# A change to a kernel

A Trainium2 kernel in raw Bass. Each change is traced through the code before it is run; then its result is given, and at the end why.

## The inputs

The reference program's inputs, by name, type and shape:

~~~text
L0_attn_x: float32 [2, 2048, 2048]
L0_attn_A_log: float32 [2048, 16]
L0_attn_D: float32 [2048]
L0_attn_x_proj_w: float32 [96, 2048]
L0_attn_dt_proj_w: float32 [2048, 64]
L0_attn_dt_proj_b: float32 [2048]
L0_ffn_W_res: float32 [16, 2048]
L0_ffn_W_pre: float32 [4, 2048]
L0_ffn_W_post: float32 [4, 2048]
L0_ffn_H_res_base: float32 [4, 4]
L0_ffn_H_pre_base: float32 [4]
L0_ffn_H_post_base: float32 [4]
L0_ffn_gate: float32 [1]
L0_ffn_W_branch: float32 [512, 512]
~~~

## The kernel

This version passes the check below. Parts that the changes do not touch are left out, as marked.

~~~python
from contextlib import ExitStack
import concourse.bass as bass
from concourse import mybir
F32 = mybir.dt.float32
ALU = mybir.AluOpType
ACT = mybir.ActivationFunctionType
AX = mybir.AxisListType
P = 128
BATCH, SEQ, D = 2, 2048, 2048
TOKENS = BATCH * SEQ
STREAMS = 4
W = D // STREAMS
KB = W // P
DT = D // P
TPR = P // STREAMS
Q = 4
GT = Q * TPR
G = 8
R = G * Q
BLOCKS = TOKENS // (G * GT)
GH = 2 * G
HALVES = TOKENS // (GH * GT)
RING = 4
S = 16
RANK = 64
NP = RANK + 2 * S
NL = 24
T = 512
CHUNKS = TOKENS // T
CPB = SEQ // T
LN_EPS = 1e-5
RMS_EPS = 1.1920929e-07
TAU_INV = 10.0
ITERS_PER_ABSORB = 7
ABSORBS = 7
ASKS = 6 + 2 * ABSORBS
STEPS = 22 + (6 * ITERS_PER_ABSORB - 1) * ABSORBS
EXP_AND_LN = "natural_log_exp_and_others"
ONE, TWO = 1, 2
C_IDENT = 0
C_HALF = C_IDENT + P
C_SEL = C_HALF + 8
C_STREAM = C_SEL + Q * P
C_TOKEN = C_STREAM + STREAMS
C_COLS = C_TOKEN + TPR
class Memory:
    def __init__(self, nc, ctx, tag):
        self.nc, self.ctx, self.tag = nc, ctx, tag
    def sb(self, name, shape):
        return self.ctx.enter_context(self.nc.sbuf_tensor(f"{self.tag}_{name}", shape, F32))
    def ps(self, name, shape):
        return self.ctx.enter_context(self.nc.psum_tensor(f"{self.tag}_{name}", shape, F32))
def signals(nc, ctx, tag, names, pairs=("stored",)):
    s = {n: ctx.enter_context(nc.semaphore(f"{tag}_{n}")) for n in names}
    for n in pairs:
        s[n] = [ctx.enter_context(nc.semaphore(f"{tag}_{n}{h}")) for h in range(2)]
    return s
class Chain:
    def __init__(self, eng, sem, base):
        self.eng, self.sem, self.base, self.steps = eng, sem, base, 0
    def done(self, ins):
        ins.then_inc(self.sem, 1)
        self.steps += 1
    def wait(self):
        self.eng.wait_ge(self.sem, self.base + self.steps)
    def then(self, ins):
        self.done(ins)
        self.wait()
def bcast(ap, shape):
    return ap.broadcast_to(shape)
def row_statistics(nc, e, m, s, rows, b, rms):
    V = nc.vector
# ... lines 73 to 121 left out
def normalise(nc, m, tile, r):
    return nc.scalar.activation(tile, tile, ACT.Identity, scale=m.row[:, 1, bass.ds(r, 1)],
                                bias=m.row[:, 2, bass.ds(r, 1)])
# ... lines 125 to 127 left out
    def load(n, h):
        sp.wait_ge(s["loaded"][h], (n // 2 + 1) * 16)
        sp.dma_start(rows[:, bass.ds((n % (2 * G)) * Q, Q), :],
                     rows_of(src, n)).then_inc(s["loaded"][h], 16)
# ... lines 132 to 138 left out
def rows_of(x, n):
    return x[bass.ts(n, Q * P), :].rearrange("(q p) c -> p q c", p=P)
# ... lines 141 to 148 left out
        m.sb(n, [P, 8]) for n in ("sum8", "var8", "ve", "msq", "pow1", "pow2", "t8"))
# ... lines 150 to 153 left out
def pool_roots(nc, e, m, s, b, rms):
    e.wait_ge(s["ve"], (b * 2 if rms else b) + 1)
    nc.gpsimd.tensor_tensor(m.pow1[:, :], m.ve[:, :], m.minus_half, ALU.pow).then_inc(s["pow"], 1)
    if rms:
        e.wait_ge(s["ve"], b * 2 + 2)
        nc.gpsimd.tensor_tensor(m.pow2[:, :], m.msq[:, :], m.minus_half, ALU.pow).then_inc(s["pow"], 1)
def ffn_program(nc, tag, s, src, dst, consts, w_logit, base, gate, w_branch):
    with ExitStack() as ctx:
        m = Memory(nc, ctx, tag)
        V, A, PE, POOL = nc.vector, nc.scalar, nc.tensor, nc.gpsimd
        const = m.sb("const", [P, C_COLS])
        ident = const[:, C_IDENT:C_IDENT + P]
# ... lines 166 to 203 left out
        def _(sp):
            sp.dma_start(const[:, :], consts).then_inc(s["const"], 16)
            sp.dma_start(wl[:, :, :], w_logit).then_inc(s["weights"], 16)
            sp.dma_start(wb[:, :, :], w_branch).then_inc(s["weights"], 16)
            sp.dma_start(base_b[:, :], base.partition_broadcast(P)).then_inc(s["weights"], 16)
            sp.dma_start(gate_b[:, :], gate.partition_broadcast(P)).then_inc(s["weights"], 16)
            load_groups(sp, s, xh, src)
            def load_again(n, h):
                sp.wait_ge(s["again"][h], (n // 2 + 1) * 16)
                sp.dma_start(ring[:, bass.ds((n % RING) * Q, Q), :],
                             rows_of(src, n)).then_inc(s["again"][h], 16)
            for h in range(2):
                sp.sem_inc(s["again"][h], 16)
            sp.wait_ge(s["logits"], TWO + HALVES * GH)
            for n in range(RING):
                load_again(n, n % 2)
            with sp.Fori(RING // 2, GH // 2, 1) as i:
                for h in range(2):
                    sp.wait_ge(s["stored"][h], (i - RING // 2) * 16 + 32)
                    load_again(i * 2 + h, h)
        def slot_rows(n):
            return (ring, (n % RING) * Q) if n < GH else (xh, (n - GH) * Q)
        @block.gpsimd
        def _(pool):
            pool.wait_ge(s["const"], 16)
            with pool.Fori(0, BLOCKS, 1) as b:
                pool_roots(nc, pool, m, s, b, True)
            def build_pre(n, h, half):
                pool.wait_ge(s["coef"], half + 1)
                pool.wait_ge(s["xp_full"], n + 1)
                POOL.tensor_tensor(
                    pre_blk[:, h, :, :], bcast(token_mask.unsqueeze(1), [P, Q, TPR]),
                    bcast(m5[:, :, bass.ds(n, 1), 4], [P, Q, TPR]), ALU.mult).then_inc(s["pre_blk"], 1)
            def build_mix(n, h):
                pool.wait_ge(s["blk_free"], n + 1)
                for q in range(Q):
                    POOL.tensor_tensor(
                        mix_blk[:, h, q, :, :], bcast(token_mask.unsqueeze(2), [P, TPR, 4]),
                        bcast(m5[:, q, bass.ds(n, 1), 0:4], [P, TPR, 4]),
                        ALU.mult).then_inc(s["mix_blk"], 1)
                POOL.tensor_tensor(
                    post_blk[:, h, :, :], bcast(ident.unsqueeze(2), [P, P, 4]),
                    bcast(h_post[:, bass.ds(n, 1), :], [P, P, 4]), ALU.mult).then_inc(s["post_blk"], 1)
            build_pre(0, 0, 0)
            for half in range(HALVES):
                with pool.Fori(half * GH // 2, (half + 1) * GH // 2 - 1, 1) as i:
                    for h in range(2):
                        build_pre(i * 2 + h + 1, 1 - h, half)
                        build_mix(i * 2 + h, h)
                end = (half + 1) * GH
                build_pre(end - 1, 1, half)
                build_mix(end - 2, 0)
                build_mix(end - 1, 1)
                if half + 1 < HALVES:
                    build_pre(end, 0, half + 1)
# ... lines 259 to 283 left out
            def coefficients_to_rows(half):
                pe.wait_ge(s["h5"], half + 1)
                for q in range(Q):
                    pe.wait_ge(s["rp_free"], half * Q + q + 1)
                    PE.matmul(rp[:, :], sel[:, q, :], h5[:, :, :, :].rearrange("p g i j -> p (g i j)"),
                              start=True, stop=True).then_inc(s["rp_full"], 1)
            def mix(half):
                def pre_mix(n):
                    rows, r = slot_rows(n)
                    if half == 0:
                        pe.wait_ge(s["norm_again"], n * Q + Q)
                    pe.wait_ge(s["pre_blk"], n + 1)
                    pe.wait_ge(s["xpT_in"], n + 1)
                    for k in range(KB):
                        for q in range(Q):
                            mm = PE.matmul(xp[:, k * GT + q * TPR:k * GT + (q + 1) * TPR],
                                           rows[:, r + q, k * P:(k + 1) * P], pre_blk[:, n % 2, q, :],
                                           start=True, stop=True)
                    mm.then_inc(s["xp_full"], 1)
                def branch(n):
                    pe.wait_ge(s["xpT_in"], ONE + n + 1)
                    pe.wait_ge(s["y_in"], n + 1)
                    for k in range(KB):
                        mm = PE.matmul(yp[:, :], xpT[:, k * GT:(k + 1) * GT], wb[:, k, :],
                                       start=(k == 0), stop=(k == KB - 1))
                    mm.then_inc(s["y_full"], 1)
# ... lines 310 to 346 left out
            act.sem_inc(s["y_in"], ONE)
# ... lines 348 to 351 left out
            def transposed(n, h):
                act.wait_ge(s["logits"], n + 1)
                for k in range(KB):
                    act.wait_ge(s["tp_full"], n * KB + k + 1)
                    A.activation(xT[:, h, k::KB, :],
                                 tp[k][:, :].rearrange("p (n j) -> p j n", j=STREAMS),
                                 ACT.Copy).then_inc(s["xT_in"], 1)
            def logits_in(n):
                act.wait_ge(s["logits"], TWO + n + 1)
                A.activation(lg[:, bass.ds(n, 1), :], lp[:, :].unsqueeze(1), ACT.Copy).then_inc(s["lg_in"], 1)
            def normalise_group(n):
                act.wait_ge(s["row"], n // G + 1)
                for q in range(Q):
                    normalise(nc, m, xh[:, bass.ds((n % GH) * Q + q, 1), :], n * Q + q).then_inc(s["norm"], 1)
# ... lines 366 to 378 left out
            def normalise_again(n, h):
                act.wait_ge(s["again"][h], 16 + (n // 2 + 1) * 16)
                for q in range(Q):
                    normalise(nc, m, ring[:, bass.ds((n % RING) * Q + q, 1), :],
                              n * Q + q).then_inc(s["norm_again"], 1)
            def softmax_functions(half):
                for i, (out, in_, f) in enumerate(
                        [(hp[:, :, :], hp[:, :, :], ACT.Exp)]
                        + [(tmp[:, :, :], z[:, :, :], ACT.Exp), (sm[:, :, :], sm[:, :, :], ACT.Ln)] * 2
                        + [(pr[:, :, :], z[:, :, :], ACT.Exp)]):
                    act.wait_ge(s["ask"], half * ASKS + i + 1)
                    A.activation(out, in_, f).then_inc(s["given"], 1)
            def absorb_functions(half, a):
                act.wait_ge(s["ask"], half * ASKS + 6 + a * 2 + 1)
                A.activation(luv[:, :, :, :], uv[:, :, :, :], ACT.Ln).then_inc(s["given"], 1)
                act.wait_ge(s["ask"], half * ASKS + 6 + a * 2 + 2)
                A.activation(pr[:, :, :], z[:, :, :], ACT.Exp).then_inc(s["given"], 1)
            def pre_mixed(n):
                act.wait_ge(s["xp_full"], TWO + n + 1)
                act.wait_ge(s["y_full"], n + 1)
                A.activation(xpT[:, :], xp[:, :], ACT.Copy).then_inc(s["xpT_in"], 1)
            def branched(n, h):
                act.wait_ge(s["y_full"], ONE + n + 1)
                A.activation(y_sb[:, h, :], yp[:, :], ACT.Copy).then_inc(s["y_in"], 1)
# ... lines 403 to 468 left out
            def by_row(t):
                return t[:, :, :].rearrange("p g (i j) -> p g i j", i=4)
            def by_col(t):
                return t[:, :, :].rearrange("p g (i j) -> p g j i", i=4)
            def over(v):
                return bcast(v.unsqueeze(3), g4)
# ... lines 475 to 478 left out
                def ask(ins):
                    nonlocal asked
                    ins.then_inc(s["ask"], 1)
                    asked += 1
                    dve.wait_ge(s["given"], half * ASKS + asked)
# ... lines 484 to 563 left out
FFN_SIGNALS = ["const", "weights", "coef", "blk_free", "pre_blk", "mix_blk", "post_blk", "norm", "norm_again",
# ... lines 565 to 567 left out
def project_program(nc, tag, s, src, normed, projected, consts, w_proj):
    with ExitStack() as ctx:
        m = Memory(nc, ctx, tag)
        V, A, PE = nc.vector, nc.scalar, nc.tensor
        const = m.sb("const", [P, C_SEL])
        ident = const[:, C_IDENT:C_IDENT + P]
# ... lines 574 to 577 left out
        CG = T // GT
# ... lines 579 to 583 left out
        FOUR = len(tp)
        @block.sync
        def _(sp):
            sp.dma_start(const[:, :], consts[:, 0:C_SEL]).then_inc(s["const"], 16)
            sp.dma_start(wp[:, :, :], w_proj).then_inc(s["weights"], 16)
            load_groups(sp, s, xh, src)
        @block.gpsimd
        def _(pool):
            pool.wait_ge(s["const"], 16)
            with pool.Fori(0, BLOCKS, 1) as b:
                pool_roots(nc, pool, m, s, b, False)
        @block.vector
        def _(dve):
            dve.wait_ge(s["const"], 16)
            with dve.Fori(0, BLOCKS, 1) as b:
                row_statistics(nc, dve, m, s, xh, b, False)
        @block.tensor
        def _(pe):
            pe.wait_ge(s["const"], 16)
            pe.wait_ge(s["weights"], 16)
            for b in range(BLOCKS):
                for g in range(G):
                    n = b * G + g
                    pe.wait_ge(s["norm"], n * Q + Q)
                    for k in range(KB):
                        pe.wait_ge(s["xT_in"], n * KB + k + 1)
                        for q in range(Q):
                            mm = PE.transpose(tp[k][:, q * P:(q + 1) * P],
                                              xh[:, (b % 2) * R + g * Q + q, k * P:(k + 1) * P], ident)
                        mm.then_inc(s["tp_full"], 1)
                    if g % CG == CG - 1:
                        c = n // CG
                        pe.wait_ge(s["xT_in"], FOUR + (n + 1) * KB)
                        pe.wait_ge(s["proj_in"], c + 1)
                        for d in range(DT):
                            mm = PE.matmul(pp[c % 2][:, :], wp[:, d, :], xT[:, d, c % 2, :],
                                           start=(d == 0), stop=(d == DT - 1))
                        mm.then_inc(s["proj_full"], 1)
        @block.scalar
        def _(act):
            act.sem_inc(s["xT_in"], FOUR)
            act.sem_inc(s["proj_in"], TWO)
            act.sem_inc(s["stored"][0], 16)
            act.sem_inc(s["stored"][0], 16)
            act.sem_inc(s["stored"][1], 16)
            def normalise_group(n):
                act.wait_ge(s["row"], n // G + 1)
                for q in range(Q):
                    normalise(nc, m, xh[:, bass.ds((n % (2 * G)) * Q + q, 1), :],
                              n * Q + q).then_inc(s["norm"], 1)
            with act.Fori(0, BLOCKS, 1) as b:
                normalise_group(b * G)
                normalise_group(b * G + 1)
                for h in range(2):
                    c = b * 2 + h
                    for g in range(CG):
                        n = c * CG + g
                        if h * CG + g + 2 < G:
                            normalise_group(n + 2)
                        for k in range(KB):
                            act.wait_ge(s["tp_full"], n * KB + k + 1)
                            if g == 0 and k == 0:
                                act.wait_ge(s["stored"][0], (c + 1) * 16)
                                act.wait_ge(s["proj_in"], c + 1)
                            A.activation(xT[:, k::KB, h, g * GT:(g + 1) * GT],
                                         tp[k][:, :].rearrange("p (n j) -> p j n", j=STREAMS),
                                         ACT.Copy).then_inc(s["xT_in"], 1)
                    act.wait_ge(s["xT_in"], FOUR + (c + 1) * CG * KB)
                    act.dma_start(normed[bass.ts(c, DT * P), :].rearrange("(d p) t -> p d t", p=P),
                                  xT[:, :, h, :]).then_inc(s["stored"][0], 16)
                    act.wait_ge(s["proj_full"], c + 1)
                    act.wait_ge(s["stored"][1], (c + 1) * 16)
                    A.activation(proj[:, :], pp[h][:, :], ACT.Copy).then_inc(s["proj_in"], 1)
                    act.wait_ge(s["proj_in"], TWO + c + 1)
                    act.dma_start(projected[:, bass.ts(c, T)], proj[:, :]).then_inc(s["stored"][1], 16)
            act.wait_ge(s["stored"][0], 32 + 16 * CHUNKS)
            act.wait_ge(s["stored"][1], 16 + 16 * CHUNKS)
PROJECT_SIGNALS = ["const", "weights", "norm", "tp_full", "xT_in", "proj_full", "proj_in",
                   "bn", "stat", "ve", "pow", "row"]
C_CHAN = S + 2
HSLOTS = 8
GSLOTS = 4
ASLOTS = 3
PIECE = 2 * S // (DT // 2)
CHUNK_LOADS = 16 * (1 + DT // 2)
K = CHUNKS * DT
def scan_program(nc, tag, s, x_in, normed, projected, x_out, consts, channels, w_dt, keep):
    with ExitStack() as ctx:
        m = Memory(nc, ctx, tag)
        V, A, PE, POOL = nc.vector, nc.scalar, nc.tensor, nc.gpsimd
        ident = m.sb("ident", [P, P])
        keep_sb = m.sb("keep", [P, K])
        bc = m.sb("bc", [P, 2, 2 * S, T])
# ... lines 677 to 679 left out
        chan = m.sb("chan", [P, 2, C_CHAN])
        wdt = m.sb("wdt", [RANK, 2, P])
        neg_a = m.sb("neg_a", [P, 2, S])
        mag, ex, rl, ln1p = (m.sb(n, [P, T]) for n in ("mag", "ex", "rl", "ln1p"))
        neg_dt = m.sb("neg_dt", [P, 2, T])
        diag_d = m.sb("diag_d", [P, 2, P])
        h_last = m.sb("h_last", [P, DT, S])
        h_first = m.sb("h_first", [P, 2, S])
        bx = m.sb("bx", [P, ASLOTS, T])
        hs = m.sb("hs", [P, HSLOTS, T])
        ch = m.sb("ch", [P, GSLOTS, T])
        y_sb = m.sb("y_sb", [P, T])
        o_sb = m.sb("o_sb", [P, 2, T // P, P])
        decay = [m.ps(f"decay{i}", [P, T]) for i in range(ASLOTS)]
        u = m.ps("u", [P, T])
        acc = [m.ps(f"acc{i}", [P, T]) for i in range(2)]
        dt_raw = m.ps("dt_raw", [P, T])
        turned = m.ps("turned", [P, T])
        block = ctx.enter_context(nc.Block())
        x_tok = x_in.rearrange("(n j) c -> n (j c)", j=STREAMS)
        out_tok = x_out.rearrange("(n j) c -> n (j c)", j=STREAMS)
        def token_block(x, k):
            return x[bass.ds((k // DT) * T, T), bass.ds((k % DT) * P, P)].rearrange("(a p) c -> p a c", p=P)
        def reuse(n):
            return ASLOTS if n == 0 else 1
        @block.sync
        def _(sp):
            def load(k, h):
                sp.wait_ge(s["diag"], k + 1)
                sp.dma_start(chan[:, h, :], channels[bass.ts(k % DT, P), :]).then_inc(s["params"][h], 16)
                sp.dma_start(wdt[:, h, :], w_dt[bass.ts(k % DT, RANK), :]).then_inc(s["params"][h], 16)
                sp.wait_ge(s["skip"], k + 1)
                sp.dma_start(xn[:, h, :], normed[bass.ts(k, P), :]).then_inc(s["xn"][h], 16)
                sp.wait_ge(s["turned"], k + 1)
                sp.dma_start(x_blk[:, h, :, :], token_block(x_tok, k)).then_inc(s["x_blk"][h], 16)
            def load_dt_in(c):
                sp.dma_start(dt_in[:, bass.ds(c % 2, 1), :],
                             projected[0:RANK, bass.ts(c, T)].unsqueeze(1)).then_inc(s["chunk"], 16)
            def load_states(c, i):
                sp.dma_start(bc[:, bass.ds(c % 2, 1), bass.ds(i * PIECE, PIECE), :],
                             projected[bass.ds(RANK + i * PIECE, PIECE), bass.ts(c, T)]
                             .unsqueeze(0).unsqueeze(0).partition_broadcast(P)).then_inc(s["chunk"], 16)
            sp.dma_start(ident[:, :], consts[:, C_IDENT:C_IDENT + P]).then_inc(s["const"], 16)
            sp.dma_start(keep_sb[:, :], keep).then_inc(s["const"], 16)
            load_dt_in(0)
            for i in range(DT // 2):
                load_states(0, i)
            with sp.Fori(0, CHUNKS - 1, 1) as c:
                for h in range(2):
                    load(c * DT + h, h)
                sp.wait_ge(s["chunk"], (c + 1) * CHUNK_LOADS)
                sp.wait_ge(s["scaled"], HSLOTS + c * DT * S)
                load_dt_in(c + 1)
                load_states(c + 1, 0)
                with sp.Fori(1, DT // 2, 1) as i:
                    for h in range(2):
                        load(c * DT + i * 2 + h, h)
                    load_states(c + 1, i)
            with sp.Fori(0, DT // 2, 1) as i:
                for h in range(2):
                    load((CHUNKS - 1) * DT + i * 2 + h, h)
        @block.scalar
        def _(act):
            act.preload_act_table_set(EXP_AND_LN)
            act.sem_inc(s["dt_read"], ONE)
            act.sem_inc(s["y_in"], ONE)
            act.sem_inc(s["turned_in"], ONE)
            act.sem_inc(s["stored"][0], 16)
            act.sem_inc(s["stored"][1], 16)
            def softplus(k, h):
                act.wait_ge(s["params"][h], (k // 2) * 32 + 32)
                A.activation(neg_a[:, h, :], chan[:, h, 0:S], ACT.Exp).then_inc(s["neg_a"], 1)
                act.wait_ge(s["dt_raw"], k + 1)
                A.activation(mag[:, :], dt_raw[:, :], ACT.Abs, bias=chan[:, h, S + 1:S + 2]).then_inc(s["soft"], 1)
                act.wait_ge(s["neg_dt"], k + 1)
                A.activation(rl[:, :], dt_raw[:, :], ACT.Relu, bias=chan[:, h, S + 1:S + 2]).then_inc(s["dt_read"], 1)
                act.wait_ge(s["soft"], k * 3 + 1)
                A.activation(ex[:, :], mag[:, :], ACT.Exp, scale=-1.0).then_inc(s["soft"], 1)
                act.wait_ge(s["soft"], k * 3 + 2)
                A.activation(ln1p[:, :], ex[:, :], ACT.Ln, bias=1.0).then_inc(s["soft"], 1)
            def step(k, h, first=False, last=False):
                act.wait_ge(s["neg_a"], k + 1)
                act.wait_ge(s["neg_dt"], ONE + k + 1)
                for n in range(S):
                    U = k * S + n
                    act.wait_ge(s["scan"], U + reuse(n))
                    A.activation(decay[n % ASLOTS][:, :], neg_dt[:, h, :], ACT.Exp,
                                 scale=neg_a[:, h, n:n + 1]).then_inc(s["decay"], 1)
                    if n == 6 and not first:
                        copy_sum(k - 1, 1 - h)
                    if n == 9 and not last:
                        softplus(k + 1, 1 - h)
                    if n == 12 and not first:
                        copy_turned(k - 1, 1 - h)
            def copy_sum(k, h):
                act.wait_ge(s["summed"], GSLOTS + (k + 1) * S)
                act.wait_ge(s["turned"], TWO + k)
                A.activation(y_sb[:, :], acc[h][:, :], ACT.Copy).then_inc(s["y_in"], 1)
            def copy_turned(k, h):
                act.wait_ge(s["turned"], TWO + k + 1)
                act.wait_ge(s["stored"][h], (k // 2) * 16 + 16)
                A.activation(o_sb[:, h, :, :].rearrange("p a c -> p (a c)"), turned[:, :],
                             ACT.Copy).then_inc(s["turned_in"], 1)
                act.wait_ge(s["turned_in"], ONE + k + 1)
                act.dma_start(token_block(out_tok, k), o_sb[:, h, :, :]).then_inc(s["stored"][h], 16)
            softplus(0, 0)
            step(0, 0, first=True)
            with act.Fori(0, (K - 2) // 2, 1) as i:
                step(i * 2 + 1, 1)
                step(i * 2 + 2, 0)
            step(K - 1, 1, last=True)
            copy_sum(K - 1, 1)
            copy_turned(K - 1, 1)
            for h in range(2):
                act.wait_ge(s["stored"][h], 16 + 16 * K // 2)
        @block.vector
        def _(dve):
            dve.memset(h_last[:, :, :], 0.0).then_inc(s["state"], 1)
            dve.sem_inc(s["scan"], ASLOTS)
            dve.sem_inc(s["neg_dt"], ONE)
            dve.sem_inc(s["bx"], ONE)
            dve.sem_inc(s["diag"], TWO)
            dve.wait_ge(s["const"], 32)
            def make_neg_dt(k, h):
                dve.wait_ge(s["soft"], k * 3 + 3)
                dve.wait_ge(s["dt_read"], ONE + k + 1)
                V.scalar_tensor_tensor(neg_dt[:, h, :], rl[:, :], -1.0, ln1p[:, :],
                                       ALU.mult, ALU.subtract).then_inc(s["neg_dt"], 1)
                V.tensor_scalar(diag_d[:, h, :], ident[:, :], chan[:, h, S:S + 1], None,
                                ALU.mult).then_inc(s["diag"], 1)
            def make_u(k, h):
                dve.wait_ge(s["neg_dt"], ONE + k + 1)
                dve.wait_ge(s["xn"][h], (k // 2) * 16 + 16)
                dve.wait_ge(s["bx"], ONE + k * S)
                V.scalar_tensor_tensor(u[:, :], neg_dt[:, h, :], -1.0, xn[:, h, :],
                                       ALU.mult, ALU.mult).then_inc(s["u"], 1)
            def step(k, h, first=False, last=False):
                slot = (k // DT) % 2
                def make_input(n):
                    U = k * S + n
                    dve.wait_ge(s["scan"], U + reuse(n))
                    V.tensor_tensor(bx[:, n % ASLOTS, :], u[:, :], bc[:, bass.ds(slot, 1), n, :]
                                    .rearrange("p a t -> p (a t)"), ALU.mult).then_inc(s["bx"], 1)
                def scan(n):
                    U = k * S + n
                    if n == 0:
                        dve.wait_ge(s["first"], k + 1)
                    if n == HSLOTS:
                        dve.wait_ge(s["state"], k * 2 + 2)
                    dve.wait_ge(s["scaled"], U + 1)
                    dve.wait_ge(s["decay"], U + 1)
                    dve.wait_ge(s["bx"], ONE + U + 1)
                    V.tensor_tensor_scan(hs[:, n % HSLOTS, :], decay[n % ASLOTS][:, :], bx[:, n % ASLOTS, :],
                                         h_first[:, h, n:n + 1], ALU.mult, ALU.add).then_inc(s["scan"], 1)
                def save(k, half):
                    dve.wait_ge(s["scan"], ASLOTS + k * S + (half + 1) * HSLOTS)
                    V.tensor_scalar(h_last[:, bass.ds(k % DT, 1), half * HSLOTS:(half + 1) * HSLOTS],
                                    hs[:, :, T - 1].unsqueeze(1), 1.0, None, ALU.mult).then_inc(s["state"], 1)
                dve.wait_ge(s["chunk"], (k // DT + 1) * CHUNK_LOADS)
                dve.wait_ge(s["u"], k + 1)
                make_input(0)
                if not first:
                    save(k - 1, 1)
                make_input(1)
                dve.wait_ge(s["state"], k * 2 + 1)
                V.tensor_scalar(h_first[:, h, :], h_last[:, bass.ds(k % DT, 1), :].rearrange("p a n -> p (a n)"),
                                keep_sb[:, bass.ds(k, 1)], None, ALU.mult).then_inc(s["first"], 1)
                for n in range(S):
                    if 1 <= n < S - 1:
                        make_input(n + 1)
                    if n == HSLOTS:
                        save(k, 0)
                    if n == S - 2 and not last:
                        make_neg_dt(k + 1, 1 - h)
                    if n == S - 1 and not last:
                        make_u(k + 1, 1 - h)
                    scan(n)
            make_neg_dt(0, 0)
# ... lines 858 to 863 left out
        @block.gpsimd
        def _(pool):
            pool.sem_inc(s["scaled"], HSLOTS)
            with pool.Fori(0, K // 2, 1) as i:
                for h in range(2):
                    k = i * 2 + h
                    for n in range(S):
                        U = k * S + n
                        pool.wait_ge(s["summed"], U + 1)
                        pool.wait_ge(s["scan"], ASLOTS + U + 1)
                        POOL.tensor_tensor(ch[:, n % GSLOTS, :], hs[:, n % HSLOTS, :],
                                           bc[:, bass.ds((k // DT) % 2, 1), S + n, :]
                                           .rearrange("p a t -> p (a t)"), ALU.mult).then_inc(s["scaled"], 1)
        @block.tensor
        def _(pe):
            pe.sem_inc(s["summed"], GSLOTS)
            pe.sem_inc(s["turned"], TWO)
            pe.sem_inc(s["skip"], TWO)
            pe.wait_ge(s["const"], 32)
            def raw_dt(k, h):
                pe.wait_ge(s["params"][h], (k // 2) * 32 + 32)
                pe.wait_ge(s["chunk"], (k // DT + 1) * CHUNK_LOADS)
                pe.wait_ge(s["dt_read"], k + 1)
                PE.matmul(dt_raw[:, :], wdt[:, h, :], dt_in[:, bass.ds((k // DT) % 2, 1), :]
                          .rearrange("p a t -> p (a t)"), start=True, stop=True).then_inc(s["dt_raw"], 1)
            def turn(k, h):
                pe.wait_ge(s["turned_in"], k + 1)
                pe.wait_ge(s["y_in"], ONE + k + 1)
                pe.wait_ge(s["x_blk"][h], (k // 2) * 16 + 16)
                PE.matmul(turned[:, :], ident[:, :], x_blk[:, h, :, :].rearrange("p a c -> p (a c)"),
                          start=True, stop=False)
                for a in range(T // P):
                    mm = PE.matmul(turned[:, a * P:(a + 1) * P], y_sb[:, a * P:(a + 1) * P], ident[:, :],
                                   start=False, stop=(a == T // P - 1))
                mm.then_inc(s["turned"], 1)
            def step(k, h, first=False, last=False):
                pe.wait_ge(s["diag"], TWO + k + 1)
                pe.wait_ge(s["u"], k + 1)
                pe.wait_ge(s["xn"][h], (k // 2) * 16 + 16)
                if not first:
                    pe.wait_ge(s["y_in"], k)
                PE.matmul(acc[h][:, :], diag_d[:, h, :], xn[:, h, :], start=True,
                          stop=False).then_inc(s["skip"], 1)
                for n in range(S):
                    pe.wait_ge(s["scaled"], HSLOTS + k * S + n + 1)
                    mm = PE.matmul(acc[h][:, :], ident[:, :], ch[:, n % GSLOTS, :],
                                   start=False, stop=(n == S - 1))
                    mm.then_inc(s["summed"], 1)
                    if n == 2 and not last:
                        raw_dt(k + 1, 1 - h)
                    if n == 5 and not first:
                        turn(k - 1, 1 - h)
            raw_dt(0, 0)
            step(0, 0, first=True)
            with pe.Fori(0, (K - 2) // 2, 1) as i:
                step(i * 2 + 1, 1)
                step(i * 2 + 2, 0)
            step(K - 1, 1, last=True)
            turn(K - 1, 1)
SCAN_SIGNALS = ["const", "chunk", "turned", "dt_read", "y_in", "turned_in", "neg_a", "dt_raw", "soft",
                "neg_dt", "scan", "decay", "state", "first", "skip", "diag", "bx", "u", "scaled", "summed"]
def build(nc, x, w_logit, base, gate, w_branch, w_proj, channels, w_dt, consts, keep, out):
    def scratch(name, shape):
        return nc.dram_tensor(name, shape, F32, kind="Internal").ap()
    x1, x2 = (scratch(n, [TOKENS * STREAMS, W]) for n in ("x1", "x2"))
    normed = scratch("normed", [K * P, T])
    projected = scratch("projected", [NP, TOKENS])
    with ExitStack() as ctx:
        ffn1, ffn2 = (signals(nc, ctx, n, FFN_SIGNALS, ("stored", "loaded", "again")) for n in ("ffn1", "ffn2"))
        project = signals(nc, ctx, "project", PROJECT_SIGNALS, ("stored", "loaded"))
        scan = signals(nc, ctx, "scan", SCAN_SIGNALS, ("stored", "params", "xn", "x_blk"))
        ffn_program(nc, "ffn1", ffn1, x, x1, consts, w_logit, base, gate, w_branch)
        project_program(nc, "project", project, x1, normed, projected, consts, w_proj)
        scan_program(nc, "scan", scan, x1, normed, projected, x2, consts, channels, w_dt, keep)
        ffn_program(nc, "ffn2", ffn2, x2, out, consts, w_logit, base, gate, w_branch)
# ... lines 939 to 951 left out
def kernel(L0_attn_x, L0_attn_A_log, L0_attn_D, L0_attn_x_proj_w, L0_attn_dt_proj_w, L0_attn_dt_proj_b,
# ... lines 953 to 957 left out
    def tiles(w):
        return np.ascontiguousarray(w.T.reshape(-1, P, w.shape[0]).transpose(1, 0, 2))
# ... lines 960 to 975 left out
    aps = {n: nc.dram_tensor(f"{n}_dram", a.shape, F32, kind="ExternalInput").ap() for n, a in arrays.items()}
    out = nc.dram_tensor("out_dram", [TOKENS * STREAMS, W], F32, kind="ExternalOutput").ap()
# ... lines 978 to 981 left out
~~~

## The check

Each version is built for the chip and then run in the instruction-level simulator with its race detector on. The run must end, and the outputs must be finite and agree with the reference within bounds. A version can fail by a data race, a semaphore race, a deadlock, NaN or inf, wrong values, a read of memory that it has not written, or a refusal by the build. The simulator fills memory that was never written with NaN and refuses most reads of bytes that still belong to an earlier tile.

## Change 1, to the kernel above

~~~diff
--- before.py
+++ after.py
@@ -661,11 +661,16 @@
 PROJECT_SIGNALS = ["const", "weights", "norm", "tp_full", "xT_in", "proj_full", "proj_in",
                    "bn", "stat", "ve", "pow", "row"]
 C_CHAN = S + 2
+PE_STATES = (5, 10, 15)
+DVE_STATES = tuple(n for n in range(S) if n not in PE_STATES)
+NPE, NDVE = len(PE_STATES), len(DVE_STATES)
 HSLOTS = 8
 GSLOTS = 4
 ASLOTS = 3
+SCAN_CREDIT = 4
 PIECE = 2 * S // (DT // 2)
-CHUNK_LOADS = 16 * (1 + DT // 2)
+B_LOADS = 16 * (S // PIECE)
+C_LOADS = 16 * (1 + S // PIECE)
 K = CHUNKS * DT
 def scan_program(nc, tag, s, x_in, normed, projected, x_out, consts, channels, w_dt, keep):
     with ExitStack() as ctx:
@@ -680,7 +685,7 @@
         chan = m.sb("chan", [P, 2, C_CHAN])
         wdt = m.sb("wdt", [RANK, 2, P])
         neg_a = m.sb("neg_a", [P, 2, S])
-        mag, ex, rl, ln1p = (m.sb(n, [P, T]) for n in ("mag", "ex", "rl", "ln1p"))
+        rl, ln1p = (m.sb(n, [P, T]) for n in ("rl", "ln1p"))
         neg_dt = m.sb("neg_dt", [P, 2, T])
         diag_d = m.sb("diag_d", [P, 2, P])
         h_last = m.sb("h_last", [P, DT, S])
@@ -690,18 +695,30 @@
         ch = m.sb("ch", [P, GSLOTS, T])
         y_sb = m.sb("y_sb", [P, T])
         o_sb = m.sb("o_sb", [P, 2, T // P, P])
+        decay_sb = m.sb("decay_sb", [P, T])
+        u_sb = m.sb("u_sb", [P, T])
+        u_time = m.sb("u_time", [P, T // P, P])
+        b_diag = m.sb("b_diag", [P, 2, NPE, T // P, P])
         decay = [m.ps(f"decay{i}", [P, T]) for i in range(ASLOTS)]
         u = m.ps("u", [P, T])
         acc = [m.ps(f"acc{i}", [P, T]) for i in range(2)]
-        dt_raw = m.ps("dt_raw", [P, T])
-        turned = m.ps("turned", [P, T])
+        bx_pe = m.ps("bx_pe", [P, T])
+        dt_raw = turned = turned_u = m.ps("work", [P, T])
         block = ctx.enter_context(nc.Block())
         x_tok = x_in.rearrange("(n j) c -> n (j c)", j=STREAMS)
         out_tok = x_out.rearrange("(n j) c -> n (j c)", j=STREAMS)
         def token_block(x, k):
             return x[bass.ds((k // DT) * T, T), bass.ds((k % DT) * P, P)].rearrange("(a p) c -> p a c", p=P)
-        def reuse(n):
-            return ASLOTS if n == 0 else 1
+        def ring_slot(n):
+            return DVE_STATES.index(n) % ASLOTS
+        def slot_used(k, n):
+            i = DVE_STATES.index(n)
+            last = DVE_STATES[i - ASLOTS] if i >= ASLOTS else max(
+                v for v in DVE_STATES if ring_slot(v) == i) - S
+            return SCAN_CREDIT + k * S + last + 1
+        def pe_used(k, n):
+            j = PE_STATES.index(n)
+            return SCAN_CREDIT + k * S + (PE_STATES[j - 1] if j else PE_STATES[-1] - S) + 1
         @block.sync
         def _(sp):
             def load(k, h):
@@ -715,61 +732,88 @@
             def load_dt_in(c):
                 sp.dma_start(dt_in[:, bass.ds(c % 2, 1), :],
                              projected[0:RANK, bass.ts(c, T)].unsqueeze(1)).then_inc(s["chunk"], 16)
-            def load_states(c, i):
+            def load_states(c, i, signal):
                 sp.dma_start(bc[:, bass.ds(c % 2, 1), bass.ds(i * PIECE, PIECE), :],
                              projected[bass.ds(RANK + i * PIECE, PIECE), bass.ts(c, T)]
-                             .unsqueeze(0).unsqueeze(0).partition_broadcast(P)).then_inc(s["chunk"], 16)
+                             .unsqueeze(0).unsqueeze(0).partition_broadcast(P)).then_inc(signal, 16)
             sp.dma_start(ident[:, :], consts[:, C_IDENT:C_IDENT + P]).then_inc(s["const"], 16)
             sp.dma_start(keep_sb[:, :], keep).then_inc(s["const"], 16)
             load_dt_in(0)
             for i in range(DT // 2):
-                load_states(0, i)
+                load_states(0, i, s["b"] if i < DT // 4 else s["chunk"])
             with sp.Fori(0, CHUNKS - 1, 1) as c:
                 for h in range(2):
                     load(c * DT + h, h)
-                sp.wait_ge(s["chunk"], (c + 1) * CHUNK_LOADS)
+                sp.wait_ge(s["b"], (c + 1) * B_LOADS)
+                sp.wait_ge(s["chunk"], c * C_LOADS + C_LOADS)
                 sp.wait_ge(s["scaled"], HSLOTS + c * DT * S)
                 load_dt_in(c + 1)
-                load_states(c + 1, 0)
-                with sp.Fori(1, DT // 2, 1) as i:
-                    for h in range(2):
-                        load(c * DT + i * 2 + h, h)
-                    load_states(c + 1, i)
+                load_states(c + 1, 0, s["b"])
+                for first, signal in ((1, s["b"]), (DT // 4, s["chunk"])):
+                    with sp.Fori(first, DT // 4 * (1 if first == 1 else 2), 1) as i:
+                        for h in range(2):
+                            load(c * DT + i * 2 + h, h)
+                        load_states(c + 1, i, signal)
             with sp.Fori(0, DT // 2, 1) as i:
                 for h in range(2):
                     load((CHUNKS - 1) * DT + i * 2 + h, h)
         @block.scalar
         def _(act):
             act.preload_act_table_set(EXP_AND_LN)
-            act.sem_inc(s["dt_read"], ONE)
             act.sem_inc(s["y_in"], ONE)
-            act.sem_inc(s["turned_in"], ONE)
+            act.sem_inc(s["u_in"], ONE)
             act.sem_inc(s["stored"][0], 16)
             act.sem_inc(s["stored"][1], 16)
-            def softplus(k, h):
+            def softplus_abs(k, h):
                 act.wait_ge(s["params"][h], (k // 2) * 32 + 32)
                 A.activation(neg_a[:, h, :], chan[:, h, 0:S], ACT.Exp).then_inc(s["neg_a"], 1)
                 act.wait_ge(s["dt_raw"], k + 1)
-                A.activation(mag[:, :], dt_raw[:, :], ACT.Abs, bias=chan[:, h, S + 1:S + 2]).then_inc(s["soft"], 1)
                 act.wait_ge(s["neg_dt"], k + 1)
+                A.activation(ln1p[:, :], dt_raw[:, :], ACT.Abs, bias=chan[:, h, S + 1:S + 2]).then_inc(s["soft"], 1)
+            def softplus_relu(k, h):
                 A.activation(rl[:, :], dt_raw[:, :], ACT.Relu, bias=chan[:, h, S + 1:S + 2]).then_inc(s["dt_read"], 1)
+            def softplus_exp(k):
                 act.wait_ge(s["soft"], k * 3 + 1)
-                A.activation(ex[:, :], mag[:, :], ACT.Exp, scale=-1.0).then_inc(s["soft"], 1)
+                A.activation(ln1p[:, :], ln1p[:, :], ACT.Exp, scale=-1.0).then_inc(s["soft"], 1)
+            def softplus_log(k):
                 act.wait_ge(s["soft"], k * 3 + 2)
-                A.activation(ln1p[:, :], ex[:, :], ACT.Ln, bias=1.0).then_inc(s["soft"], 1)
+                A.activation(ln1p[:, :], ln1p[:, :], ACT.Ln, bias=1.0).then_inc(s["soft"], 1)
+            def copy_u(k):
+                act.wait_ge(s["u"], k + 1)
+                act.wait_ge(s["u_turned"], k + 1)
+                A.activation(u_sb[:, :], u[:, :], ACT.Copy).then_inc(s["u_in"], 1)
+            def copy_turned_u(k):
+                act.wait_ge(s["u_turned"], ONE + k + 1)
+                act.wait_ge(s["bx_pe"], ONE + k * NPE)
+                A.activation(u_time[:, :, :].rearrange("p a c -> p (a c)"), turned_u[:, :],
+                             ACT.Copy).then_inc(s["u_time"], 1)
             def step(k, h, first=False, last=False):
                 act.wait_ge(s["neg_a"], k + 1)
                 act.wait_ge(s["neg_dt"], ONE + k + 1)
                 for n in range(S):
-                    U = k * S + n
-                    act.wait_ge(s["scan"], U + reuse(n))
-                    A.activation(decay[n % ASLOTS][:, :], neg_dt[:, h, :], ACT.Exp,
+                    if n in PE_STATES:
+                        act.wait_ge(s["scan"], pe_used(k, n))
+                        out = decay_sb
+                    else:
+                        act.wait_ge(s["scan"], slot_used(k, n))
+                        out = decay[ring_slot(n)]
+                    A.activation(out[:, :], neg_dt[:, h, :], ACT.Exp,
                                  scale=neg_a[:, h, n:n + 1]).then_inc(s["decay"], 1)
+                    if n == 1:
+                        copy_u(k)
+                    if n == 3:
+                        copy_turned_u(k)
                     if n == 6 and not first:
                         copy_sum(k - 1, 1 - h)
+                    if n == 8 and not last:
+                        softplus_abs(k + 1, 1 - h)
                     if n == 9 and not last:
-                        softplus(k + 1, 1 - h)
-                    if n == 12 and not first:
+                        softplus_relu(k + 1, 1 - h)
+                    if n == 10 and not last:
+                        softplus_exp(k + 1)
+                    if n == 11 and not last:
+                        softplus_log(k + 1)
+                    if n == 13 and not first:
                         copy_turned(k - 1, 1 - h)
             def copy_sum(k, h):
                 act.wait_ge(s["summed"], GSLOTS + (k + 1) * S)
@@ -780,9 +824,12 @@
                 act.wait_ge(s["stored"][h], (k // 2) * 16 + 16)
                 A.activation(o_sb[:, h, :, :].rearrange("p a c -> p (a c)"), turned[:, :],
                              ACT.Copy).then_inc(s["turned_in"], 1)
-                act.wait_ge(s["turned_in"], ONE + k + 1)
+                act.wait_ge(s["turned_in"], k + 1)
                 act.dma_start(token_block(out_tok, k), o_sb[:, h, :, :]).then_inc(s["stored"][h], 16)
-            softplus(0, 0)
+            softplus_abs(0, 0)
+            softplus_relu(0, 0)
+            softplus_exp(0)
+            softplus_log(0)
             step(0, 0, first=True)
             with act.Fori(0, (K - 2) // 2, 1) as i:
                 step(i * 2 + 1, 1)
@@ -795,14 +842,14 @@
         @block.vector
         def _(dve):
             dve.memset(h_last[:, :, :], 0.0).then_inc(s["state"], 1)
-            dve.sem_inc(s["scan"], ASLOTS)
+            dve.sem_inc(s["scan"], SCAN_CREDIT)
             dve.sem_inc(s["neg_dt"], ONE)
             dve.sem_inc(s["bx"], ONE)
             dve.sem_inc(s["diag"], TWO)
             dve.wait_ge(s["const"], 32)
             def make_neg_dt(k, h):
                 dve.wait_ge(s["soft"], k * 3 + 3)
-                dve.wait_ge(s["dt_read"], ONE + k + 1)
+                dve.wait_ge(s["dt_read"], k + 1)
                 V.scalar_tensor_tensor(neg_dt[:, h, :], rl[:, :], -1.0, ln1p[:, :],
                                        ALU.mult, ALU.subtract).then_inc(s["neg_dt"], 1)
                 V.tensor_scalar(diag_d[:, h, :], ident[:, :], chan[:, h, S:S + 1], None,
@@ -810,15 +857,15 @@
             def make_u(k, h):
                 dve.wait_ge(s["neg_dt"], ONE + k + 1)
                 dve.wait_ge(s["xn"][h], (k // 2) * 16 + 16)
-                dve.wait_ge(s["bx"], ONE + k * S)
+                dve.wait_ge(s["bx"], ONE + k * NDVE)
+                dve.wait_ge(s["u_in"], k + 1)
                 V.scalar_tensor_tensor(u[:, :], neg_dt[:, h, :], -1.0, xn[:, h, :],
                                        ALU.mult, ALU.mult).then_inc(s["u"], 1)
             def step(k, h, first=False, last=False):
                 slot = (k // DT) % 2
                 def make_input(n):
-                    U = k * S + n
-                    dve.wait_ge(s["scan"], U + reuse(n))
-                    V.tensor_tensor(bx[:, n % ASLOTS, :], u[:, :], bc[:, bass.ds(slot, 1), n, :]
+                    dve.wait_ge(s["scan"], slot_used(k, n))
+                    V.tensor_tensor(bx[:, ring_slot(n), :], u[:, :], bc[:, bass.ds(slot, 1), n, :]
                                     .rearrange("p a t -> p (a t)"), ALU.mult).then_inc(s["bx"], 1)
                 def scan(n):
                     U = k * S + n
@@ -828,14 +875,19 @@
                         dve.wait_ge(s["state"], k * 2 + 2)
                     dve.wait_ge(s["scaled"], U + 1)
                     dve.wait_ge(s["decay"], U + 1)
-                    dve.wait_ge(s["bx"], ONE + U + 1)
-                    V.tensor_tensor_scan(hs[:, n % HSLOTS, :], decay[n % ASLOTS][:, :], bx[:, n % ASLOTS, :],
+                    if n in PE_STATES:
+                        dve.wait_ge(s["bx_pe"], ONE + k * NPE + PE_STATES.index(n) + 1)
+                        factor, addend = decay_sb[:, :], bx_pe[:, :]
+                    else:
+                        dve.wait_ge(s["bx"], ONE + k * NDVE + DVE_STATES.index(n) + 1)
+                        factor, addend = decay[ring_slot(n)][:, :], bx[:, ring_slot(n), :]
+                    V.tensor_tensor_scan(hs[:, n % HSLOTS, :], factor, addend,
                                          h_first[:, h, n:n + 1], ALU.mult, ALU.add).then_inc(s["scan"], 1)
                 def save(k, half):
-                    dve.wait_ge(s["scan"], ASLOTS + k * S + (half + 1) * HSLOTS)
+                    dve.wait_ge(s["scan"], SCAN_CREDIT + k * S + (half + 1) * HSLOTS)
                     V.tensor_scalar(h_last[:, bass.ds(k % DT, 1), half * HSLOTS:(half + 1) * HSLOTS],
                                     hs[:, :, T - 1].unsqueeze(1), 1.0, None, ALU.mult).then_inc(s["state"], 1)
-                dve.wait_ge(s["chunk"], (k // DT + 1) * CHUNK_LOADS)
+                dve.wait_ge(s["b"], (k // DT + 1) * B_LOADS)
                 dve.wait_ge(s["u"], k + 1)
                 make_input(0)
                 if not first:
@@ -845,7 +897,7 @@
                 V.tensor_scalar(h_first[:, h, :], h_last[:, bass.ds(k % DT, 1), :].rearrange("p a n -> p (a n)"),
                                 keep_sb[:, bass.ds(k, 1)], None, ALU.mult).then_inc(s["first"], 1)
                 for n in range(S):
-                    if 1 <= n < S - 1:
+                    if n >= 1 and n + 1 in DVE_STATES:
                         make_input(n + 1)
                     if n == HSLOTS:
                         save(k, 0)
@@ -864,30 +916,63 @@
         @block.gpsimd
         def _(pool):
             pool.sem_inc(s["scaled"], HSLOTS)
-            with pool.Fori(0, K // 2, 1) as i:
-                for h in range(2):
-                    k = i * 2 + h
-                    for n in range(S):
-                        U = k * S + n
-                        pool.wait_ge(s["summed"], U + 1)
-                        pool.wait_ge(s["scan"], ASLOTS + U + 1)
-                        POOL.tensor_tensor(ch[:, n % GSLOTS, :], hs[:, n % HSLOTS, :],
-                                           bc[:, bass.ds((k // DT) % 2, 1), S + n, :]
-                                           .rearrange("p a t -> p (a t)"), ALU.mult).then_inc(s["scaled"], 1)
+            pool.wait_ge(s["const"], 32)
+            def make_b_diag(c):
+                k = c * DT
+                pool.wait_ge(s["b"], (c + 1) * B_LOADS)
+                for j, n in enumerate(PE_STATES):
+                    POOL.tensor_tensor(
+                        b_diag[:, bass.ds((k // DT) % 2, 1), j, :, :].rearrange("p o a t -> p (o a) t"),
+                        bc[:, bass.ds((k // DT) % 2, 1), n, :].rearrange("p o (a t) -> p (o a) t", t=P),
+                        bcast(ident[:, :].unsqueeze(1), [P, T // P, P]), ALU.mult).then_inc(s["b_diag"], 1)
+            def products(c, begin, end):
+                with pool.Fori(begin // 2, end // 2, 1) as i:
+                    for h in range(2):
+                        k = c * DT + i * 2 + h
+                        for n in range(S):
+                            U = k * S + n
+                            if h == 0 and n == 0:
+                                pool.wait_ge(s["chunk"], (c + 1) * C_LOADS)
+                            pool.wait_ge(s["summed"], U + 1)
+                            pool.wait_ge(s["scan"], SCAN_CREDIT + U + 1)
+                            POOL.tensor_tensor(ch[:, n % GSLOTS, :], hs[:, n % HSLOTS, :],
+                                               bc[:, bass.ds((k // DT) % 2, 1), S + n, :]
+                                               .rearrange("p a t -> p (a t)"), ALU.mult).then_inc(s["scaled"], 1)
+            make_b_diag(0)
+            with pool.Fori(0, CHUNKS - 1, 1) as c:
+                products(c, 0, DT - 4)
+                pool.wait_ge(s["bx_pe"], ONE + c * DT * NPE)
+                make_b_diag(c + 1)
+                products(c, DT - 4, DT)
+            products(CHUNKS - 1, 0, DT)
         @block.tensor
         def _(pe):
             pe.sem_inc(s["summed"], GSLOTS)
             pe.sem_inc(s["turned"], TWO)
             pe.sem_inc(s["skip"], TWO)
+            pe.sem_inc(s["u_turned"], ONE)
+            pe.sem_inc(s["bx_pe"], ONE)
             pe.wait_ge(s["const"], 32)
             def raw_dt(k, h):
                 pe.wait_ge(s["params"][h], (k // 2) * 32 + 32)
-                pe.wait_ge(s["chunk"], (k // DT + 1) * CHUNK_LOADS)
-                pe.wait_ge(s["dt_read"], k + 1)
+                pe.wait_ge(s["chunk"], (k // DT + 1) * C_LOADS)
                 PE.matmul(dt_raw[:, :], wdt[:, h, :], dt_in[:, bass.ds((k // DT) % 2, 1), :]
                           .rearrange("p a t -> p (a t)"), start=True, stop=True).then_inc(s["dt_raw"], 1)
+            def turn_u(k):
+                pe.wait_ge(s["u_in"], ONE + k + 1)
+                for a in range(T // P):
+                    mm = PE.transpose(turned_u[:, a * P:(a + 1) * P], u_sb[:, a * P:(a + 1) * P], ident[:, :])
+                mm.then_inc(s["u_turned"], 1)
+            def make_input(k, n):
+                pe.wait_ge(s["b_diag"], (k // DT + 1) * NPE)
+                pe.wait_ge(s["u_time"], k + 1)
+                pe.wait_ge(s["scan"], pe_used(k, n))
+                for a in range(T // P):
+                    mm = PE.matmul(bx_pe[:, a * P:(a + 1) * P], u_time[:, a, :],
+                                   b_diag[:, bass.ds((k // DT) % 2, 1), PE_STATES.index(n), a, :]
+                                   .rearrange("p o t -> p (o t)"), start=True, stop=True)
+                mm.then_inc(s["bx_pe"], 1)
             def turn(k, h):
-                pe.wait_ge(s["turned_in"], k + 1)
                 pe.wait_ge(s["y_in"], ONE + k + 1)
                 pe.wait_ge(s["x_blk"][h], (k // 2) * 16 + 16)
                 PE.matmul(turned[:, :], ident[:, :], x_blk[:, h, :, :].rearrange("p a c -> p (a c)"),
@@ -909,18 +994,34 @@
                     mm = PE.matmul(acc[h][:, :], ident[:, :], ch[:, n % GSLOTS, :],
                                    start=False, stop=(n == S - 1))
                     mm.then_inc(s["summed"], 1)
-                    if n == 2 and not last:
+                    if n + 5 in PE_STATES:
+                        make_input(k, n + 5)
+                    if n == 3 and not last:
+                        pe.wait_ge(s["u_time"], k + 1)
                         raw_dt(k + 1, 1 - h)
-                    if n == 5 and not first:
+                    if n == 7 and not first:
+                        if last:
+                            pe.wait_ge(s["u_time"], k + 1)
+                        else:
+                            pe.wait_ge(s["dt_read"], k + 2)
                         turn(k - 1, 1 - h)
+                    if n == 14 and not last:
+                        if first:
+                            pe.wait_ge(s["dt_read"], k + 2)
+                        else:
+                            pe.wait_ge(s["turned_in"], k)
+                        turn_u(k + 1)
             raw_dt(0, 0)
+            pe.wait_ge(s["dt_read"], 1)
+            turn_u(0)
             step(0, 0, first=True)
             with pe.Fori(0, (K - 2) // 2, 1) as i:
                 step(i * 2 + 1, 1)
                 step(i * 2 + 2, 0)
             step(K - 1, 1, last=True)
+            pe.wait_ge(s["turned_in"], K - 1)
             turn(K - 1, 1)
-SCAN_SIGNALS = ["const", "chunk", "turned", "dt_read", "y_in", "turned_in", "neg_a", "dt_raw", "soft",
+SCAN_SIGNALS = ["const", "chunk", "b", "b_diag", "u_in", "u_turned", "u_time", "bx_pe", "turned", "dt_read", "y_in", "turned_in", "neg_a", "dt_raw", "soft",
                 "neg_dt", "scan", "decay", "state", "first", "skip", "diag", "bx", "u", "scaled", "summed"]
 def build(nc, x, w_logit, base, gate, w_branch, w_proj, channels, w_dt, consts, keep, out):
     def scratch(name, shape):
~~~

### Trace

1. Hunks in order.
   - Constants: PE_STATES (5,10,15), 13 DVE_STATES, SCAN_CREDIT 4, B_LOADS, C_LOADS.
   - SBUF: `mag`, `ex` removed; `decay_sb`, `u_sb`, `u_time`, `b_diag` added.
   - PSUM: `bx_pe` added; `dt_raw`, `turned`, `turned_u` become one bank, "work".
   - Helpers: `ring_slot`, `slot_used`, `pe_used`.
   - sync: loads split over `b` and `chunk`.
   - scalar: softplus in four parts, in place in `ln1p`; `copy_u`, `copy_turned_u`; credits changed.
   - vector: ring by DVE index, scans of PE states read `decay_sb` and `bx_pe`.
   - gpsimd: `make_b_diag`, `products`.
   - tensor: `turn_u`, `make_input`, moved `raw_dt` and `turn`, new waits. Signal names added.

2. Space. PSUM: 3 decay + u + 2 acc + bx_pe + work = 8 banks of 2 KiB, exactly full. SBUF per partition: bc 131072, ident 512, keep 512, chan 144, wdt 1024, neg_a 128, rl and ln1p 4096, neg_dt 4096, diag_d 1024, h_last 1024, h_first 128, bx 6144, hs 16384, ch 8192, y_sb 2048, o_sb 4096, three new [P,T] 6144, b_diag 2·3·4·128·4 = 12288. Sum 199056. The declarations of `dt_in`, `xn`, `x_blk` are left out; their uses imply 4096 each, giving 211344. The Trainium skill's SBUF page gives about 208 KiB usable, 212992. It fits by 1648 bytes on that reading, but narrowly.

3. Load counts. PIECE = 32/8 = 4. Pieces 0..3 carry B on `b`: 64 = B_LOADS. Pieces 4..7 plus dt_in go on `chunk`: 80 = C_LOADS. The loops give piece 0, then 1..3 on `b`, then 4..7 on `chunk`. Can later increments meet an earlier wait? SP waits for both full counts of chunk c before issuing c+1, so no. Slot reuse is held by `sp.wait_ge(s["scaled"], HSLOTS + c * DT * S)`: all products of c-1, hence all their scans and inputs, are done. Pool reads C only after `chunk`, DVE reads B only after `b`.

4. Ring. DVE indices: 0,1,2,3,4,6,7,8,9,11,12,13,14 → slots 0,1,2,0,1,2,0,1,2,0,1,2,0. For k=0, slot_used is 3, 1, 2 for n=0,1,2; credit 4 meets them. For n=3 it is 5 (scan 0), for n=6 it is 7 (scan 2), for n=14 it is 16 (scan 11). At k=1, n=0: 4+16-2+1 = 19, scan 14 of step 0. These name the actual previous users. pe_used: 4+16k, then +6, then +11, meaning scans 15 of k-1, 5 and 10. DVE makes 0 and 1 up front, 2,3,4 at n=1,2,3, 6 at n=5, 11 at n=10, 14 at n=13: 13 per step, each before its scan, matching `ONE + k * NDVE + ... + 1`.

5. Operands. Ordinary scans take decay from PSUM and bx from SBUF; PE-state scans take `decay_sb` from SBUF and `bx_pe` from PSUM. At most one PSUM tensor input, as the PSUM page requires. Pool touches only bc, ident, b_diag, hs and ch, all SBUF. PE operands `u_sb`, `u_time`, `b_diag` are SBUF.

6. Values. `turn_u` gives [time, channel] blocks. `make_input` computes u_time.T @ (ident · B[t]) = u[channel,t]·B[t], the wanted product. Four `start=True` writes into one bank clear bits, not data, and nothing accumulates onto them. In `turn`, the opening start and four adding matmuls run consecutively on PE, so no other start in that bank intervenes.

7. Work bank, step k. `raw_dt(k+1)` at n=3 waits u_time ≥ k+1: ACT has read the transposed u(k). `turn(k-1)` at n=7 waits dt_read ≥ k+2; with no credit, relu(k+1) gives exactly k+2. Abs is earlier on ACT's strict FIFO and reads the same bytes. `turn_u(k+1)` at n=14 waits turned_in ≥ k, reached by copy_turned(k-1). First trip: dt_read ≥ 1 before turn_u(0), u_time ≥ 1 before raw_dt(1), dt_read ≥ 2 before turn_u(1). Last trip, k=127: turn(126) waits u_time ≥ 128, then turned_in ≥ 127 before turn(127). Every reuse is covered.

8. u path. make_u(k) waits u_in ≥ k+1, i.e. copy_u(k-1). copy_u(k) waits u ≥ k+1 and u_turned ≥ k+1, i.e. turn_u(k-1), so u_sb is free. copy_turned_u(k) waits bx_pe ≥ 1+3k, so step k-1 has finished with u_time. Overwrites are closed.
   Does anything separate ACT's `copy_u` read of bank u from DVE's `make_input` reads of it? No line does for the first inputs, `make_input(0)` to `make_input(3)`: both follow `u`, and neither waits for the other. The PSUM page says even two reads of one bank by ScalarE and VectorE collide on silicon. No write takes part and values are unaffected in a plain memory model; whether the check's detector counts read against read is not stated. This stays open as a risk.

9. In-place softplus. Abs(k+1) at n=8 waits neg_dt ≥ k+2, which make_neg_dt(k) supplies, so ln1p and rl are free. Exp waits soft 3k'+1, Ln 3k'+2, DVE 3k'+3 and dt_read ≥ k'+1. Three soft increments per step match.

10. Cycles. PE at the end of step k (n=14) blocks on copy_u(k+1). That needs decays 0 and 1 of k+1 (scans 14 and 12 of k) and make_u(k+1), issued before scan 15. None needs matmul 15. PE at n=0 of step k blocks on u_time: ACT decay 3 needs scan 0, which needs product 8 of k-1, already possible. PE at n=7 blocks on relu(k+1) after ACT decay 9, which needs scan 6; scan 5 has bx_pe from PE n=0, and dt_raw(k+1) came at n=3. PE at n=10 awaits scan 10, whose input was issued at n=5 and whose decay follows relu. copy_sum at ACT n=6 needs only matmul 15 of k-1. copy_turned at n=13 needs turn at PE n=7, before turn_u at 14. No cycle appears.

11. SP and Pool. load(k) stops at turn(k-2), PE step k-1 n=7; chan(k+1) is needed at step k n=3, later. The last chunk piece follows load(16c+15), which needs turn(13) in step 14, while raw_dt of the next chunk is in step 15. make_b_diag(c+1) precedes local step 12, needs pieces 0..3 issued after load(16c+7), and waits bx_pe ≥ 1+48c, so its slot's chunk c-1 readers have finished. PE waits b_diag ≥ 3(c+1) before reading.

12. Remaining waits. Output DMA waits turned_in ≥ k+1, its own copy with no credit. y_sb keeps turned ≥ TWO+k. Semaphores grow by six; the ffn list is partly left out, so the total cannot be formed.

13. Weighing. No overwrite, cycle, wrong value or unwritten read was found. The riskiest new access is the shared work bank, closed by the u_time, dt_read and turned_in waits on PE. Remaining doubts are the unordered ACT/DVE reads of bank u and the narrow SBUF margin. The forecast is that the version will pass.

Verdict before the run: it passes the check (chance of passing: 80 in 100).

### Result

The version failed with a data race.

~~~text
PsumBankConflict: PSUM bank conflict (core 0): DVE READ(scan_u) and the earlier Activation READ(scan_u) both use PSUM bank 3, partitions 0-31, and nothing orders them: the earlier instruction is Activation instruction #905 and engine DVE is only synchronized with Activation instructions through #902.
Prior Instruction I-8568 : ACT Activation wait:S[scan_u_turned]>=1 out=[dt.float32@scan_u_sb_set:[[512, 128], [1, 512]]] in=[dt.float32@scan_u_set:[[512, 128], [1, 512]], 0, 1, 0] func=ActivationFunctionType.Copy  update:S[scan_u_in]++1
Current Instruction I-8957 : DVE TensorTensor wait:S[scan_scan]>=3 out=[dt.float32@scan_bx_set:[[1536, 128], [1, 512]]] in=[dt.float32@scan_u_set:[[512, 128], [1, 512]], dt.float32@scan_bc_set:[[32768, 128], [1, 512]]] op=AluOpType.mult  update:S[scan_bx]++1
~~~

## Trying a fix

Step 8 found this fault. ACT I-8568 is `copy_u` reading `scan_u`; DVE I-8957 is `make_input` reading the same bank 3. DVE is synchronised with Activation only through #902, not #905. DVE must await that copy's `u_in` before its first input.

~~~diff
--- before.py
+++ after.py
@@ -890,4 +890,5 @@
                 dve.wait_ge(s["b"], (k // DT + 1) * B_LOADS)
                 dve.wait_ge(s["u"], k + 1)
+                dve.wait_ge(s["u_in"], ONE + k + 1)
                 make_input(0)
                 if not first:
~~~

With credit ONE, `ONE + k + 1` counts `copy_u(k)`, so every DVE read of `u` in step k follows it. The new wait could deadlock, but `copy_u(k)` needs only `make_u(k)`, `turn_u(k - 1)` and decays 0 and 1, freed by scans 14 and 12 of step k - 1; none needs a DVE instruction of step k. No space is added. A hidden conflict in another bank is the main remaining risk. Chance of passing: 86 in 100.

The patched version passed the check.

The pass confirms that one wait removes the reported conflict and shows no second fault; the patched version was not run on a chip. It cures the fault, giving up the overlap of `copy_u(k)` with `make_input(0)` and with the `save` behind it. `make_u`'s own `u_in` wait is now redundant. "needs only" is incomplete: on ACT's queue, `copy_u(k)` for k ≥ 1 also follows the rest of step k - 1.

## Why change 1 failed

By the Trainium skill's PSUM page, ScalarE and VectorE reads of one bank and quadrant at the same time collide, raise an error and mostly return wrong data. A chip is exposed whenever the two overlap. Before the change only DVE wrote and read `u`, so no second engine could meet it in that bank. The `u_in` wait in `make_u` orders only the next write of `u`, not the two reads.

The trace in hindsight. Step 8 found the exact pair and the exact rule, then set it aside: "No write takes part and values are unaffected in a plain memory model". That reasoned by values, and the step left open whether the detector counts read against read. The text of the check does not name PSUM bank conflicts, but the cited page counts reads against reads as a collision, so the unordered pair should have been weighed as a likely failure. Step 13 put the doubt below the "shared work bank" and forecast a pass.

The bank-reuse argument of step 7 and the ring values of step 4 recount correctly. The narrow SBUF margin named as a second doubt did not cause this failure; the patched version leaves the allocations alone and passes.

To carry over. When a change gives a PSUM tile a second reader on another engine, look for a wait that orders the two reads, not only each read after the write: ScalarE and VectorE reads of one bank and quadrant that can overlap in time conflict even though neither writes.
